# Folding the second feed-forward bias into the affine step and the hidden bias: boot loads, DVE and PE set-up, bias rows, and the feed-forward output product

A Trainium2 kernel in raw Bass, reviewed for correctness before it was run.

## The reference

~~~python
import numpy as np
import jax
import jax.numpy as jnp
def _softmax(x, axis=-1):
    return jax.nn.softmax(x, axis=axis)
def _gelu(x):
    return jax.nn.gelu(x, approximate=True)
def _silu(x):
    return jax.nn.silu(x)
def _sigmoid(x):
    return jax.nn.sigmoid(x)
def _layernorm(x, axis=-1, eps=1e-05):
    m = jnp.mean(x, axis=axis, keepdims=True)
    v = jnp.var(x, axis=axis, keepdims=True)
    return (x - m) / jnp.sqrt(v + eps)
def _scatter_add(tgt, idx, src, axis=0):
    return tgt.at[idx].add(src)
def _segment_sum(src, seg, n):
    return jax.ops.segment_sum(src, seg, n)
kernel_name = 'mk_gnn_preln_d2_gnn_r64_707eb5'
def setup_inputs(seed: int=0):
    np.random.seed(seed)
    _w = jnp.asarray
    def _rec_inputs():
        import jax
        import jax.numpy as jnp
        _gk = jax.random.key(seed)
        x = -0.0005121 + 1.001 * jax.random.normal(jax.random.fold_in(_gk, 1), (100000, 32), jnp.float32)
        src = jax.random.randint(jax.random.fold_in(_gk, 2), (50000,), 0, 100000, jnp.int32)
        dst = jnp.minimum((100000 * jax.random.uniform(jax.random.fold_in(_gk, 3), (50000,)) ** 2.0).astype(jnp.int32), 99999)
        _o = jnp.argsort(dst, stable=True)
        src = src[_o]
        dst = dst[_o]
        edge_attr_2 = jax.random.uniform(jax.random.fold_in(_gk, 11), (50000, 2), jnp.float32, 0.0, 1)
        return (x, src, dst, edge_attr_2)
    x, src, dst, edge_attr_2 = _rec_inputs()
    def _L0_gnn_setup():
        import jax, jax.numpy as jnp
        import numpy as np
        N_NODES = 100000
        N_EDGES = 50000
        IN_CH = 32
        OUT_CH = 32
        DIM = 2
        KSIZE = 3
        def _basis(pseudo):
            p = jnp.clip(pseudo, 0.0, 1.0)
            grid = jnp.linspace(0.0, 1.0, KSIZE, dtype=p.dtype)
            dist = jnp.abs(p[:, :, None] - grid[None, None, :])
            b = jnp.maximum(1.0 - dist * (KSIZE - 1), 0.0)
            basis = jnp.einsum('ea,eb->eab', b[:, 0], b[:, 1])
            return basis.reshape(p.shape[0], -1)
        key = jax.random.key(seed)
        k1, k2, k3, k4, k5, k6 = jax.random.split(key, 6)
        x = jax.random.normal(k1, (N_NODES, IN_CH), dtype=jnp.float32)
        pseudo = jax.random.uniform(k2, (N_EDGES, DIM), dtype=jnp.float32)
        weight = jax.random.normal(k3, (KSIZE * KSIZE, IN_CH, OUT_CH), dtype=jnp.float32) / np.sqrt(IN_CH)
        root_w = jax.random.normal(k4, (OUT_CH, IN_CH), dtype=jnp.float32) / np.sqrt(IN_CH)
        root_b = jax.random.normal(k5, (OUT_CH,), dtype=jnp.float32) * 0.01
        edge_index = jax.random.randint(k6, (2, N_EDGES), 0, N_NODES, dtype=jnp.int64)
        return {'x': x, 'pseudo': pseudo, 'weight': weight, 'root_w': root_w, 'root_b': root_b, 'edge_index': edge_index}
    _L0_gnn_all = _L0_gnn_setup()
    _L0_gnn_in = {k: v for k, v in _L0_gnn_all.items() if k in ('weight', 'root_w', 'root_b')}
    del _L0_gnn_all
    def _L1_gnn_setup():
        import jax, jax.numpy as jnp
        import numpy as np
        H, C = (8, 32)
        N, E = (100000, 25000)
        NEG_SLOPE = 0.2
        LN_EPS = 1e-05
        def layer_norm(x, g, b):
            mu = jnp.mean(x, axis=-1, keepdims=True)
            var = jnp.mean((x - mu) ** 2, axis=-1, keepdims=True)
            return (x - mu) * jax.lax.rsqrt(var + LN_EPS) * g + b
        def gat_conv(x, edge_index, W_gat, att_src, att_dst, bias_gat):
            n = x.shape[0]
            loops = jnp.arange(n, dtype=edge_index.dtype)
            ei = jnp.concatenate([edge_index, jnp.stack([loops, loops])], axis=1)
            src, dst = (ei[0], ei[1])
            xp = (x @ W_gat).reshape(n, H, C)
            a_src = jnp.einsum('nhc,hc->nh', xp, att_src)
            a_dst = jnp.einsum('nhc,hc->nh', xp, att_dst)
            alpha = jax.nn.leaky_relu(a_src[src] + a_dst[dst], NEG_SLOPE)
            m = jax.ops.segment_max(alpha, dst, num_segments=n)
            ea = jnp.exp(alpha - m[dst])
            denom = jax.ops.segment_sum(ea, dst, num_segments=n)
            attn = ea / (denom[dst] + 1e-16)
            msg = xp[src] * attn[..., None]
            out = jax.ops.segment_sum(msg, dst, num_segments=n)
            return out.mean(axis=1) + bias_gat
        key = jax.random.key(seed)
        ks = jax.random.split(key, 8)
        x = jax.random.normal(ks[0], (N, C), dtype=jnp.float32)
        edge_index = jax.random.randint(ks[1], (2, E), 0, N, dtype=jnp.int64)
        s = 1.0 / np.sqrt(C)
        W_gat = jax.random.normal(ks[2], (C, H * C), dtype=jnp.float32) * s
        att_src = jax.random.normal(ks[3], (H, C), dtype=jnp.float32) * s
        att_dst = jax.random.normal(ks[4], (H, C), dtype=jnp.float32) * s
        bias_gat = jnp.zeros((C,), jnp.float32)
        w1 = jax.random.normal(ks[5], (C, 128), dtype=jnp.float32) * s
        b1 = jnp.zeros((128,), jnp.float32)
        w2 = jax.random.normal(ks[6], (128, C), dtype=jnp.float32) / np.sqrt(128)
        b2 = jnp.zeros((C,), jnp.float32)
        g1 = jnp.ones((C,), jnp.float32)
        be1 = jnp.zeros((C,), jnp.float32)
        g2 = jnp.ones((C,), jnp.float32)
        be2 = jnp.zeros((C,), jnp.float32)
        return dict(x=x, edge_index=edge_index, W_gat=W_gat, att_src=att_src, att_dst=att_dst, bias_gat=bias_gat, w1=w1, b1=b1, w2=w2, b2=b2, g1=g1, be1=be1, g2=g2, be2=be2)
    _L1_gnn_all = _L1_gnn_setup()
    _L1_gnn_in = {k: v for k, v in _L1_gnn_all.items() if k in ('W_gat', 'att_src', 'att_dst', 'bias_gat', 'w1', 'b1', 'w2', 'b2', 'g1', 'be1', 'g2', 'be2')}
    del _L1_gnn_all
    return {'x': x, 'src': src, 'dst': dst, 'edge_attr_2': edge_attr_2, 'L0_gnn_weight': _L0_gnn_in['weight'], 'L0_gnn_root_w': _L0_gnn_in['root_w'], 'L0_gnn_root_b': _L0_gnn_in['root_b'], 'L1_gnn_W_gat': _L1_gnn_in['W_gat'], 'L1_gnn_att_src': _L1_gnn_in['att_src'], 'L1_gnn_att_dst': _L1_gnn_in['att_dst'], 'L1_gnn_bias_gat': _L1_gnn_in['bias_gat'], 'L1_gnn_w1': _L1_gnn_in['w1'], 'L1_gnn_b1': _L1_gnn_in['b1'], 'L1_gnn_w2': _L1_gnn_in['w2'], 'L1_gnn_b2': _L1_gnn_in['b2'], 'L1_gnn_g1': _L1_gnn_in['g1'], 'L1_gnn_be1': _L1_gnn_in['be1'], 'L1_gnn_g2': _L1_gnn_in['g2'], 'L1_gnn_be2': _L1_gnn_in['be2']}
def reference(x, src, dst, edge_attr_2, L0_gnn_weight, L0_gnn_root_w, L0_gnn_root_b, L1_gnn_W_gat, L1_gnn_att_src, L1_gnn_att_dst, L1_gnn_bias_gat, L1_gnn_w1, L1_gnn_b1, L1_gnn_w2, L1_gnn_b2, L1_gnn_g1, L1_gnn_be1, L1_gnn_g2, L1_gnn_be2):
    import jax
    import jax.numpy as jnp
    def _L0_gnn_ref(x, pseudo, weight, root_w, root_b, edge_index):
        import jax, jax.numpy as jnp
        import numpy as np
        N_NODES = 100000
        N_EDGES = 50000
        IN_CH = 32
        OUT_CH = 32
        DIM = 2
        KSIZE = 3
        def _basis(pseudo):
            p = jnp.clip(pseudo, 0.0, 1.0)
            grid = jnp.linspace(0.0, 1.0, KSIZE, dtype=p.dtype)
            dist = jnp.abs(p[:, :, None] - grid[None, None, :])
            b = jnp.maximum(1.0 - dist * (KSIZE - 1), 0.0)
            basis = jnp.einsum('ea,eb->eab', b[:, 0], b[:, 1])
            return basis.reshape(p.shape[0], -1)
        row, col = (edge_index[0], edge_index[1])
        basis = _basis(pseudo)
        messages = jnp.einsum('ek,ei,kio->eo', basis, x[row], weight)
        out = jnp.zeros((x.shape[0], weight.shape[2]), dtype=x.dtype).at[col].add(messages)
        degree = jnp.zeros((x.shape[0],), dtype=x.dtype).at[col].add(jnp.ones_like(col, dtype=x.dtype))
        out = out / jnp.maximum(degree, 1.0)[:, None]
        out = out + x @ root_w.T + root_b
        return out
    def _L1_gnn_ref(x, edge_index, W_gat, att_src, att_dst, bias_gat, w1, b1, w2, b2, g1, be1, g2, be2):
        import jax, jax.numpy as jnp
        import numpy as np
        H, C = (8, 32)
        N, E = (100000, 25000)
        NEG_SLOPE = 0.2
        LN_EPS = 1e-05
        def layer_norm(x, g, b):
            mu = jnp.mean(x, axis=-1, keepdims=True)
            var = jnp.mean((x - mu) ** 2, axis=-1, keepdims=True)
            return (x - mu) * jax.lax.rsqrt(var + LN_EPS) * g + b
        def gat_conv(x, edge_index, W_gat, att_src, att_dst, bias_gat):
            n = x.shape[0]
            loops = jnp.arange(n, dtype=edge_index.dtype)
            ei = jnp.concatenate([edge_index, jnp.stack([loops, loops])], axis=1)
            src, dst = (ei[0], ei[1])
            xp = (x @ W_gat).reshape(n, H, C)
            a_src = jnp.einsum('nhc,hc->nh', xp, att_src)
            a_dst = jnp.einsum('nhc,hc->nh', xp, att_dst)
            alpha = jax.nn.leaky_relu(a_src[src] + a_dst[dst], NEG_SLOPE)
            m = jax.ops.segment_max(alpha, dst, num_segments=n)
            ea = jnp.exp(alpha - m[dst])
            denom = jax.ops.segment_sum(ea, dst, num_segments=n)
            attn = ea / (denom[dst] + 1e-16)
            msg = xp[src] * attn[..., None]
            out = jax.ops.segment_sum(msg, dst, num_segments=n)
            return out.mean(axis=1) + bias_gat
        h = gat_conv(x, edge_index, W_gat, att_src, att_dst, bias_gat)
        h = layer_norm(h + x, g1, be1)
        ff = jax.nn.relu(h @ w1 + b1) @ w2 + b2
        return layer_norm(ff + h, g2, be2)
    edge_index = jnp.stack([src, dst])
    h = jnp.maximum(_layernorm(x, axis=-1), 0.0)
    x = x + _L0_gnn_ref(h, edge_attr_2, L0_gnn_weight, L0_gnn_root_w, L0_gnn_root_b, edge_index)
    h = jnp.maximum(_layernorm(x, axis=-1), 0.0)
    x = x + _L1_gnn_ref(h, edge_index, L1_gnn_W_gat, L1_gnn_att_src, L1_gnn_att_dst, L1_gnn_bias_gat, L1_gnn_w1, L1_gnn_b1, L1_gnn_w2, L1_gnn_b2, L1_gnn_g1, L1_gnn_be1, L1_gnn_g2, L1_gnn_be2)
    return x
_drawn_inputs = setup_inputs
def setup_inputs(seed=0):
    import zlib
    import numpy as np
    out = dict(_drawn_inputs(seed))
    spreads = {'L1_gnn_bias_gat': (0.0, 0.1),
     'L1_gnn_b1': (0.0, 0.375),
     'L1_gnn_b2': (0.0, 0.1),
     'L1_gnn_g1': (1.0, 0.2),
     'L1_gnn_be1': (0.0, 0.1),
     'L1_gnn_g2': (1.0, 0.2),
     'L1_gnn_be2': (0.0, 0.1)}
    factors = {'L0_gnn_root_b': 6.909, 'L1_gnn_att_src': 3.348, 'L1_gnn_att_dst': 8.0}
    for name, (base, spread) in spreads.items():
        noise = np.random.default_rng([zlib.crc32(name.encode()), seed]).standard_normal(out[name].shape)
        drawn = base * np.exp(spread * noise) if base else spread * noise
        out[name] = jnp.asarray(drawn.astype(out[name].dtype))
    for name, factor in factors.items():
        out[name] = (out[name] * factor).astype(out[name].dtype)
    return out
~~~

## The kernel before

This version passed the check below.

Parts that the change does not touch are left out, as marked.

~~~python
import concourse.bass as bass
from concourse import mybir
from concourse.alu_op_type import AluOpType as ALU
from contextlib import ExitStack
F32 = mybir.dt.float32
I32 = mybir.dt.int32
ACT = mybir.ActivationFunctionType
AX = mybir.AxisListType
N, E, F, H, HID, KS = 100000, 50000, 32, 8, 128, 9
P = 125
TN = N // P
NB, NJ, CE = 5, 5, 16
SE = NJ * CE
TE = NB * SE
NC = NB * NJ
CN = TN // NC
W = CE * F
G = CE // 4
GF = 4 * F
WT = G * P
EPS = 1e-5
SLOPE = 0.2
ROWS = 128
DMAS = 16 * CE
N_BOOT = 6 * 4 + 2 + 2 + 2 + 3
HALVES = 2 * NJ
UNIT_AT = (0, 1, 3, 4, 6, 7, 9)
NU = len(UNIT_AT)
SLOTS = 2 * NJ
UD = NB * (SLOTS - NU)
assert NB * SLOTS * CE == TN and UD + 2 <= NC
D_SLOTS = (7, 8, 9, 6)
CREDIT = 4
EARLY = 2
E1 = EARLY * P * SE
JOIN_AT = NJ * EARLY
X_FROM = JOIN_AT + 4
Y_FROM = X_FROM + NJ + 1
FIRST_JOIN, SECOND_JOIN = (2, 3), (6, 7)
X_END = (4, 5, 8, 9, 10)
class Uses:
    def __init__(self, depth=1):
        self.depth, self.base, self.n = depth, 0, 0
    def next(self):
        self.at = self.base + self.n
        self.room = self.at + CREDIT - min(self.n, self.depth - 1)
# ... lines 47 to 57 left out
DIFF_T = (0, 3, 0, 3, 0)
EARLY_T = (3, 4)
NORMED = (2, 0)
HE = (0, 3, 4, 0, 3)
B_USES = dict(t=3 * NU + 5 * NJ, c=3 * NU + 4 * NJ, f=4 * NU, n=3 * NU + 2 * NJ)
def node_stages(starts, waves, w):
    at = {}
    for stage, lag in (("n3", 2), ("n2", 1), ("n1", 0)):
        for u, start in enumerate(starts):
            if (start + lag) % waves == w:
                at[stage] = (u, start + lag >= waves)
# ... lines 69 to 73 left out
LAST_TURN = [NB if k < min(D_SLOTS) else max(turns_of(u) for u in range(UD) if slot_of(u) == k) for k in range(SLOTS)]
def wave(w):
# ... lines 76 to 82 left out
    return at
def turn(h, first=False, last=False):
    at = node_stages(UNIT_AT, HALVES, h)
    for stage, lag in ((("e3", 1), ("e1", 0)) if h % 2 == 0 else (("e4", 1), ("e2", 0))):
        at[stage] = ((h // 2 - lag) % NJ, h // 2 < lag)
    return {stage: (n, back) for stage, (n, back) in at.items() if not (first and back or last and not back)}
def gnn_program(nc, x, src, dst, edge_attr, w0, root_w, root_b, w_gat, att_src, att_dst, bias_gat,
                w1, b1, w2, b2, g1, be1, g2, be2, out):
    x1_table = nc.dram_tensor("x1_table", [N, F], F32, kind="Internal").ap()
    x1_plain = nc.dram_tensor("x1_plain", [P, TN * F], F32, kind="Internal").ap()
    x1_dst = nc.dram_tensor("x1_dst", [NC, P, W], F32, kind="Internal").ap()
    base_dst = nc.dram_tensor("base_dst", [NC, P, W], F32, kind="Internal").ap()
# ... lines 95 to 98 left out
    with ExitStack() as ctx:
        sb = lambda name, shape, dt=F32: ctx.enter_context(nc.sbuf_tensor(name, shape, dt))
        ps = lambda name: ctx.enter_context(nc.psum_tensor(name, [128, 512], F32))
        sem = lambda name: ctx.enter_context(nc.semaphore(name))
# ... lines 103 to 118 left out
        basis = region2[:, 0:TE * KS]
        products = region2[:, TE * KS:TE * KS + 2 * KS * GF]
        w0_bd = region2[:, 5904:5904 + KS * GF]
        w0_in = products[:, 0:KS * GF]
        attr = region1[:, 0:800]
        hats = region1[:, 800:3200]
# ... lines 125 to 128 left out
        dst_i = region1[:, 7800:7800 + TE].bitcast(I32)
        dst_f = region1[:, 8200:8200 + TE]
        att = region1[:, 8600:8600 + 2 * H * F].rearrange("p (k c) -> p k c", k=2)
        gat = region1[:, 9200:9200 + H * F]
        ring = sb("ring", [128, NJ, W])
        index = sb("index", [128, NJ, CE], I32)
        index_out = sb("index_out", [128, NJ, CE], I32)
        nodes = sb("nodes", [128, NJ, 2 * W])
        xT = sb("xT", [128, 3, WT]); hT = sb("hT", [128, 5, WT])
        sq = sb("sq", [128, 4, W]); hrow = sb("hrow", [128, 4, W])
        var = sb("var", [128, 5, CE]); std = sb("std", [128, 5, CE]); rstd = sb("rstd", [128, 5, CE])
        hid = sb("hid", [128, 4, WT])
        ident = sb("ident", [128, 128]); ident_bias = sb("ident_bias", [128, 128]); center = sb("center", [128, GF])
        root_bd = sb("root_bd", [128, GF])
        gat_bd = sb("gat_bd", [128, H * GF])
        base_bd = sb("base_bd", [128, GF])
        att_vec = sb("att_vec", [128, 2 * H])
        att_bd = sb("att_bd", [128, 4, 2 * H]); src_bd = sb("src_bd", [128, 4, H])
        w1_q = sb("w1_q", [128, 4, HID]); w2_c = sb("w2_c", [128, F])
        cols = sb("cols", [128, 8])
        ones = sb("ones", [128, 128])
        bias_row = sb("bias_row", [128, 2, W])
        g2_b = sb("g2_b", [128, F]); be2_b = sb("be2_b", [128, F])
        cont = sb("cont", [128, TE]); cont_next = sb("cont_next", [128, TE])
        head = sb("head", [128, TE]); tail = sb("tail", [128, TE])
        degree = sb("degree", [128, TE])
        scatter_to = sb("scatter_to", [128, TE], I32)
        row_cont = sb("row_cont", [33, NB * P]); row_pass = sb("row_pass", [33, NB * P])
        row_pass_back = sb("row_pass_back", [33, NB * P])
        tails = sb("tails", [128, 2 * NB * (F + 1)]); tails_row = sb("tails_row", [33, 1 + P])
        carry_in = sb("carry_in", [33, P]); carry_row = sb("carry_row", [128, P]); carry_last = sb("carry_last", [33, 1])
        carry = sb("carry", [128, 2 * NB * (F + 1)])
        next_i = sb("next_i", [128, NB], I32)
        a_ends, a_in = region2[0:F + 1, 0:1 + 2 * NB * P], region2[0:F + 1, 1280:1280 + NB * P]
        a_carry = region2[0:F + 1, 1920:1920 + NB * P], region2[0:F + 1, 2560:2560 + NB * P]
        def row_values(n):
            r, at = n * P, 10240
            parts = []
            for size in (1 + 2 * r, r + 1, r, r + 1, r):
                parts.append(region2[0:H, at:at + size])
                at += size
            assert at <= 12500
            return parts[0], (parts[1], parts[2]), (parts[3], parts[4])
        T = [ps(f"T{i}") for i in range(2)]
        C = [ps(f"C{i}") for i in range(2)]
        V = [ps(f"V{i}") for i in range(4)]
        VE = [V[0], V[1], T[1]]
# ... lines 176 to 214 left out
        squares = lambda k: unit(sq, k) if k < 4 else unit(spare, 0)
        normed = lambda k: unit(hrow, k) if k < 4 else unit(spare, 1)
        summed = unit(spare, 2)
        place = lambda k: nodes[0:P, k // 2, k % 2 * W:(k % 2 + 1) * W]
        BOOT = 0
        @block.sync
        def _(sp):
            n = [0]
            def load(to, frm, done=None, **kw):
                sp.dma_start(to, frm, **kw).then_inc(done or boot_dma, 16)
                n[0] += done is None
# ... lines 226 to 230 left out
            sp.dma_start(ring[P:ROWS, :, :].rearrange("a j (s f) -> a (j s) f", f=F),
                         root_b.rearrange("(a b f) -> a b f", a=1, b=1).to_broadcast([ROWS - P, NJ * CE, F])).then_inc(root_b_in, 16)
            sp.wait_ge(index_set, 2)
            for j in range(NJ):
                index_load(src, 0, j, None)
            load(dst_i[0:P, :].rearrange("p (b s) -> p b s", b=NB), edge_slots(dst), edges_in)
            load(attr[0:P, :].rearrange("p (b s) -> p b s", b=NB), edge_attr.rearrange("(b p s) a -> p b (s a)", b=NB, p=P), edges_in)
            for j in range(NJ):
                sp.dma_start(nodes[0:P, j, :], x_rows[:, j * 2 * W:(j + 1) * 2 * W]).then_inc(nodes_in[j], 16)
            sp.wait_ge(boot_dve, 1)
            ends = dst.rearrange("(c s) -> s c", s=SE)
            load(row_i[0:1, 0:NB * P], ends[0:1, :], ends_in, allow_slow_non_contiguous=True)
            load(row_i[0:1, NB * P:2 * NB * P], ends[SE - 1:SE, :], ends_in, allow_slow_non_contiguous=True)
            first = ends[0, :].rearrange("(b p) -> p b", b=NB)
            load(next_i[0:P - 1, :], first[1:P, :], ends_in, allow_slow_non_contiguous=True)
            load(next_i[P - 1:P, 0:NB - 1], first[0:1, 1:NB], ends_in, allow_slow_non_contiguous=True)
            load(last_i[0:P, :], dst[E1 - 1:E1].rearrange("(a f) -> a f", a=1).to_broadcast([P, 1]), ends_in)
            sp.wait_ge(boot_pool, 3)
            for t in range(4):
                q = slice(t * F, (t + 1) * F)
                load(w0_in[q, :].rearrange("f (k t o) -> f k t o", k=KS, t=4)[:, :, t, :], w0.rearrange("k f o -> f k o"))
                load(root_bd[q, q], root_w)
                load(gat[q, :], w_gat)
                load(w1_q[q, t, :], w1)
                load(cols[q, 1:2], g1.rearrange("(f a) -> f a", a=1))
                load(cols[q, 2:3], be1.rearrange("(f a) -> f a", a=1))
            load(cols[:, 0:1], b1.rearrange("(f a) -> f a", a=1))
            load(w2_c[:, :], w2)
            for k, v in enumerate((att_src, att_dst)):
                load(att[:, k, :], v.rearrange("(a h) f -> a (h f)", a=1).to_broadcast([128, H * F]))
            for k, v in enumerate((g2, be2)):
                load((g2_b, be2_b)[k][0:P, :], v.rearrange("(a f) -> a f", a=1).to_broadcast([P, F]))
            for k, v in enumerate((bias_gat, b2)):
                load(bias_row[0:1, k, 0:F], v.rearrange("(a f) -> a f", a=1))
            load(nodes[P:P + 1, :, :].rearrange("a j (s f) -> a (j s) f", f=F),
                 root_b.rearrange("(a b f) -> a b f", a=1, b=1).to_broadcast([1, NJ * 2 * CE, F]))
            assert n[0] == N_BOOT, n[0]
            def a_chunk(b, j, more):
                c = b * NJ + j
                index_load(src if more else dst, b + 1 if more else 0, j, (b + 1) * DMAS)
                sp.wait_ge(nodes_ready, c + 1)
                for to in (x1_rows, x1_plain):
                    sp.dma_start(to[:, bass.ds(c * 2 * W, 2 * W)], nodes[0:P, j, :]).then_inc(nodes_out[j], 16)
                if more:
                    sp.wait_ge(nodes_out[j], (b + 1) * 32)
                    sp.dma_start(nodes[0:P, j, :], x_rows[:, bass.ds((c + NJ) * 2 * W, 2 * W)]).then_inc(nodes_in[j], 16)
            sp.wait_ge(boot_dve, 2)
            with sp.Fori(0, NB - 1) as b:
                for j in range(NJ):
                    a_chunk(b, j, True)
            for j in range(NJ):
                a_chunk(NB - 1, j, False)
            sp.dma_start(region1[P:ROWS, :], x_rows[0:ROWS - P, 0:TE * F]).then_inc(surplus_in, 16)
            def unit_load(u, k):
                sp.dma_start(place(k), x1_plain[:, bass.ds(u * W, W)]).then_inc(unit_in[k], 16)
# ... lines 286 to 319 left out
            for h in range(HALVES):
                b_turn(NB - 1, h, turn(h), False)
            for h in range(2):
                b_turn(NB, h, turn(h, last=True), False)
            def e_load(c, j):
                sp.dma_start(nodes[0:P, j, 0:W], x1_dst[bass.ds(c, 1), :, :].rearrange("a p w -> (a p) w")).then_inc(nodes_in[j], 16)
# ... lines 326 to 362 left out
        def _(pool):
            pool.memset(ident[:, :], 0.0).then_inc(boot_pe, 1)
            pool.memset(w0_in, 0.0).then_inc(boot_pool, 1)
            pool.memset(root_bd[:, :], 0.0).then_inc(boot_pool, 1)
            pool.memset(w1_q[:, :, :], 0.0).then_inc(boot_pool, 1)
            pool.wait_ge(boot_pe, 1)
            pool.affine_select(out=ident[:, :], in_=ident[:, :], compare_op=ALU.not_equal, fill=1.0, base=0,
# ... lines 370 to 375 left out
            def gather(table, j):
                pool.sem_inc(cleared, 1)
                for s in range(CE):
                    pool.indirect_dma_start(
                        out=ring[0:ROWS, j, s * F:(s + 1) * F], out_offset=None, in_=table,
                        in_offset=bass.IndirectOffsetOnAxis(ap=index[0:ROWS, j, s:s + 1], axis=0),
                        bounds_check=last_row, oob_is_err=False).then_inc(ring_dma[j], 16)
            def gather_phase(table, phase, used):
                with pool.Fori(0, NB) as b:
# ... lines 385 to 394 left out
            def scatter_x1(c, j):
                pool.wait_ge(x1_ready, c + 1)
                pool.sem_inc(cleared, 1)
                for s in range(CE):
                    pool.indirect_dma_start(
                        out=x1_table[:, :], out_offset=bass.IndirectOffsetOnAxis(ap=index_out[0:ROWS, j, s:s + 1], axis=0),
                        in_=rows_out[0:ROWS, j, s * F:(s + 1) * F], in_offset=None,
                        bounds_check=last_row, oob_is_err=False).then_inc(rows_landed[j], 16)
            for j in range(NJ):
                gather_dst(0, j)
# ... lines 405 to 418 left out
            for c in range(NC):
                pool.wait_ge(ring_filled, c + 1)
                pool.sem_inc(cleared, 1)
                for s in range(CE):
                    e = c * CE + s
                    pool.indirect_dma_start(
                        out=out[:, :], out_offset=bass.IndirectOffsetOnAxis(ap=scatter_to[0:ROWS, e:e + 1], axis=0),
                        in_=diff[0:ROWS, e * F:(e + 1) * F], in_offset=None,
                        bounds_check=last_row, oob_is_err=False).then_inc(ring_dma[c % NJ], 16)
        @block.tensor
        def _(pe):
            tq, cq, vq, fq = Uses(2), Uses(2), Uses(3), Uses(4)
            mm = nc.tensor.matmul
            pe.sem_inc(ring_used, NJ)
            def transpose(rows, then=None):
                at, bank = tq.next()
                pe.wait_ge(t_done, tq.room)
                for g in range(G):
                    i = nc.tensor.transpose(T[bank][:, g * P:(g + 1) * P], rows[:, g * GF:(g + 1) * GF], ident[0:P, 0:P])
                    i.then_inc(t_ready, 1) if g == G - 1 else None
                return at
            def product(cols_T, right, n=GF, bias=None, plus=None, t_at=None, frees=None):
                at, bank = cq.next()
                pe.wait_ge(c_done, cq.room)
                if t_at is not None:
                    pe.wait_ge(t_done, t_at + 1 + CREDIT)
                if bias is not None:
                    mm(C[bank][0:P, :], ones[:, 0:P], bias_row[:, bias, :], start=True, stop=True, skip_group_check=True)
                if plus is not None:
                    mm(C[bank][0:P, :], ident_bias[0:P + 1, 0:P], plus, start=True, stop=True, skip_group_check=True)
                for g in range(G):
                    i = mm(C[bank][0:P, g * n:(g + 1) * n], cols_T[:, g * P:(g + 1) * P], right,
                           start=bias is None and plus is None, stop=True, skip_group_check=True)
                    if g == 0 and frees is not None:
                        i.then_inc(frees, 1)
                i.then_inc(c_ready, 1)
                return at
            pe.wait_ge(boot_pool, 6)
            pe.wait_ge(boot_dve, 2)
            for m in range(2):
                for q, (lo, hi) in enumerate(((0, 4 * P), (4 * P, NB * P))):
                    to = V[1][0:33, m * 128:m * 128 + P] if q else V[2 * m][0:33, 0:4 * P]
                    mm(to, ones[0:1, 0:33], row_s[0:1, m * NB * P + lo:m * NB * P + hi],
                       start=True, stop=True).then_inc(boot_pe, 1)
            pe.wait_ge(boot_dma, 16 * N_BOOT)
            nc.tensor.transpose(V[3][:, 256:256 + GF], root_bd[:, :], ident[:, :]).then_inc(boot_pe, 1)
            pe.wait_ge(t_done, CREDIT)
            def hidden(nT, quarters=range(4)):
                for t in quarters:
                    at, bank = fq.next()
                    pe.wait_ge(f_done, fq.room)
                    mm(V[4 - fq.depth + bank][:, 0:WT], w1_q[:, t, :], nT, start=True, stop=True).then_inc(f_ready, 1)
            def back_product(nT):
                at, bank = cq.next()
                pe.wait_ge(c_done, cq.room)
                mm(C[bank][0:P, :], ones[:, 0:P], bias_row[:, 1, :], start=True, stop=True, skip_group_check=True)
                for g in range(G):
                    mm(C[bank][0:P, g * GF:(g + 1) * GF], nT[:, g * P:(g + 1) * P], center[:, :], start=False, stop=True, skip_group_check=True)
                for t in range(4):
                    pe.wait_ge(f_done, fq.at - 3 + t + 1 + CREDIT)
                    for g in range(G):
                        i = mm(C[bank][0:P, (4 * g + t) * F:(4 * g + t + 1) * F], hid[:, t, g * P:(g + 1) * P], w2_c[:, :],
                               start=False, stop=True, skip_group_check=True)
                i.then_inc(c_ready, 1)
            def to_T(cols_T, right, t_at, bias=None, plus=None):
                at, bank = tq.next()
                pe.wait_ge(t_done, tq.room)
                pe.wait_ge(t_done, t_at + 1 + CREDIT)
                if plus is not None:
                    mm(T[bank][0:P, :], ident_bias[0:P + 1, 0:P], plus, start=True, stop=True, skip_group_check=True)
                else:
                    mm(T[bank][0:P, :], ones[:, 0:P], bias_row[:, bias, :], start=True, stop=True, skip_group_check=True)
                for g in range(G):
                    i = mm(T[bank][0:P, g * GF:(g + 1) * GF], cols_T[:, g * P:(g + 1) * P], right, start=False, stop=True, skip_group_check=True)
                i.then_inc(t_ready, 1)
            def values(j, g, pieces):
                for q in pieces:
                    at, bank = vq.next()
                    pe.wait_ge(v_done, vq.room)
                    mm(V[bank][0:P, 0:KS * F], hT[:, HE[j], g * P:(g + 1) * P], w0_bd[:, q * KS * F:(q + 1) * KS * F],
                       start=True, stop=True).then_inc(v_ready, 1)
            st_t, st = {}, {}
            def a_wave(jx, jh, jv, b):
                h, old = {}, st_t.get("h0")
                def rows_T(k):
                    if jh is not None:
                        pe.wait_ge(c_done, st[k] + 1 + CREDIT)
                        h[k] = transpose(unit(hrow, k))
                def center_rows(k):
                    if jx is not None:
# ... lines 509 to 514 left out
                def centred(k, t):
                    if jx is not None:
                        st[k] = product(xT[:, k, :], center[:, :], t_at=t, frees=ring_used if k == 0 else None)
                def dense(k):
                    if jh is not None:
# ... lines 520 to 540 left out
                if jh is not None:
                    st_t["h0"] = h[0]
            def a_block(b, first, last=False):
                for w in range(2 if last else NJ):
                    if first and w == 1:
# ... lines 546 to 814 left out
        def _(act):
# ... lines 816 to 829 left out
            def root(k):
                at, _ = nq.next()
                act.wait_ge(var_ready, at + 1)
                nc.scalar.activation(unit(std, k), unit(var, k), ACT.Sqrt, scale=1.0 / F, bias=cols[0:P, 3:4]).then_inc(std_ready, 1)
            def hidden(quarters=range(4)):
                for t in quarters:
                    at, bank = fq.next()
                    act.wait_ge(f_ready, at + 1)
                    nc.scalar.activation(hid[:, t, :], V[4 - fq.depth + bank][:, 0:WT], ACT.Relu, bias=cols[:, 0:1]).then_inc(f_done, 1)
            def affine():
                evac(xT[:, 2, :], func=ACT.Identity, scale=cols[:, 1:2], bias=cols[:, 2:3])
            def a_wave(jx, jh):
# ... lines 842 to 852 left out
                if x: square(2)
            def a_block(first, last=False):
                for w in range(2 if last else NJ):
                    a_wave(None if last else w, None if first and w == 0 or last and w == 1 else (w - 1) % NJ)
# ... lines 857 to 1038 left out
        def _(dve):
            v = nc.vector
            steps = Uses()
            R = NB * P
# ... lines 1043 to 1050 left out
            v.memset(index_out[96:ROWS, :, :], N).then_inc(index_set, 1)
            v.memset(region2[96:ROWS, 5904 + KS * GF:2 * H * TE + NJ * W], 0.0)
            dve.sem_inc(c_done, CREDIT)
            dve.sem_inc(v_done, CREDIT)
            dve.sem_inc(msgs_done, CREDIT)
            v.memset(cols[:, 3:4], EPS)
            v.memset(bias_row[:, :, :], 0.0)
            v.memset(next_i[:, :], -1).then_inc(boot_dve, 1)
            for a, value in ((ones, 1.0), (gat_bd, 0.0), (center, 0.0), (att_bd, 0.0), (src_bd, 0.0),
                             (cont, 0.0), (cont_next, 0.0), (row_cont, 0.0), (row_pass, 0.0),
                             (row_pass_back, 0.0), (tails_row, 0.0), (carry_last, 0.0), (tails, 0.0), (carry_row, 0.0)):
                i = v.memset(a[:, :] if len(a.shape) == 2 else a[:, :, :], value)
            step(i)
            for t in range(4):
                q = slice(t * F, (t + 1) * F)
                i = v.memset(center[q, q], 1.0 / F)
            step(i)
            dve.wait_ge(boot_pool, 6)
            step(v.tensor_tensor(center[:, :], ident[:, :], center[:, :], ALU.subtract))
            dve.wait_ge(ends_in, 80)
            v.tensor_copy(row_s, row_i[0:1, :]).then_inc(boot_dve, 1)
# ... lines 1072 to 1076 left out
            v.tensor_scalar(of(0), u, -2.0, 1.0, ALU.mult, ALU.add)
            v.tensor_scalar(of(1), u, 0.5, None, ALU.subtract)
            step(v.tensor_scalar(of(2), u, 1.0, 2.0, ALU.subtract, ALU.mult))
            v.tensor_scalar(of(0), of(0), 0.0, None, ALU.max)
            v.tensor_scalar(of(2), of(2), 1.0, 0.0, ALU.add, ALU.max)
# ... lines 1082 to 1092 left out
            v.tensor_tensor(blocks(cont_next)[:, :, 0:SE - 1], *same, ALU.is_equal)
            v.tensor_tensor(blocks(head), d, d[:, :, 0:1].to_broadcast([P, NB, SE]), ALU.is_equal)
            v.tensor_tensor(blocks(tail), d, d[:, :, SE - 1:SE].to_broadcast([P, NB, SE]), ALU.is_equal)
            nxt, on, past = hrow[0:P, 0, 0:NB], hrow[0:P, 1, 0:TE], hrow[0:P, 2, 0:TE]
            v.tensor_copy(nxt, next_i[0:P, :])
            step(v.tensor_copy(past, scatter_to[0:P, :]))
            step(v.tensor_copy(on, cont_next[0:P, :]))
            step(v.tensor_tensor(on.rearrange("p (b s) -> p b s", b=NB)[:, :, SE - 1], d[:, :, SE - 1], nxt, ALU.is_equal))
            step(v.tensor_tensor(past, past, dst_f[0:P, :], ALU.subtract))
            step(v.tensor_tensor(past, past, on, ALU.mult))
            step(v.tensor_tensor(past, past, dst_f[0:P, :], ALU.add))
            v.tensor_copy(scatter_to[0:P, :], past)
            last = hrow[0:P, 3, 0:1]
            step(v.tensor_copy(last, last_i[0:P, :]))
            v.tensor_tensor(open_end[0:P, :], dst_f[0:P, 0:EARLY * SE], last.to_broadcast([P, EARLY * SE]), ALU.is_equal)
            dve.wait_ge(boot_pe, 5)
            for m in range(2):
                v.tensor_copy(row_f[:, m * NB * P:m * NB * P + 4 * P], V[2 * m][0:33, 0:4 * P])
                i = v.tensor_copy(row_f[:, m * NB * P + 4 * P:(m + 1) * NB * P], V[1][0:33, m * 128:m * 128 + P])
            step(i)
            v.tensor_tensor(row_cont[:, 1:R], row_f[:, 1:R], row_f[:, R:2 * R - 1], ALU.is_equal)
            step(v.tensor_tensor(whole, row_f[:, 0:R], row_f[:, R:2 * R], ALU.is_equal))
            v.tensor_tensor(row_pass[:, 1:R], row_cont[:, 1:R], whole[:, 0:R - 1], ALU.mult)
            v.tensor_tensor(row_pass_back[:, 0:R - 1], row_cont[:, 1:R], whole[:, 1:R], ALU.mult)
            dve.wait_ge(boot_dma, 16 * N_BOOT)
            dve.wait_ge(boot_pe, 6)
            v.tensor_copy(w0_bd.rearrange("p (t o k) -> p t o k", t=4, k=KS), w0_in.rearrange("p (k t o) -> p t o k", k=KS, t=4))
            step(v.tensor_copy(root_bd[:, :], V[3][:, 256:256 + GF]))
            v.tensor_copy(cont_a[:, 0:TE], cont[0:P, :])
            step(v.memset(cont_a[:, TE:TE + 1], 0.0))
            dve.sem_inc(boot_dve, 2)
            def spread(k):
                at, _ = nq.next()
                dve.wait_ge(sq_ready, at + 1)
                v.tensor_reduce(unit(var, k), slots(squares(k)), AX.X, ALU.add).then_inc(var_ready, 1)
                return at
            def scale_of(k, at):
                dve.wait_ge(std_ready, at + 1)
                step(v.reciprocal(unit(rstd, k), unit(std, k)))
            def bank_ready():
                at, bank = cq.next()
                dve.wait_ge(c_ready, at + 1)
                return at, C[bank][0:P, :]
            def relu_rows(k, at):
                _, rows = bank_ready()
                scale_of(k, at)
                v.scalar_tensor_tensor(out=slots(normed(k)), in0=slots(rows), scalar=0.0, in1=wide(unit(rstd, k)),
                                       op0=ALU.max, op1=ALU.mult).then_inc(c_done, 1)
            def rows_over_std(k, at):
                at_c, rows = bank_ready()
                scale_of(k, at)
                v.tensor_tensor(slots(unit(hrow, k)), slots(rows), wide(unit(rstd, k)), ALU.mult).then_inc(c_done, 1)
                return at_c
            def scan_block(rows, b, on):
# ... lines 1147 to 1153 left out
            def total_block(b):
                here = slice(b * SE, (b + 1) * SE)
                feature = msgs[0:P, :].rearrange("p (t f) -> p t f", f=F)[:, here, :]
                on = cont_a[:, b * SE + 1:(b + 1) * SE + 1]
                step(v.scalar_tensor_tensor(out=feature, in0=on.unsqueeze(2).to_broadcast([P, SE, F]), scalar=-1.0, in1=feature,
                                            op0=ALU.add, op1=ALU.mult))
                for f in range(F):
                    i = v.tensor_tensor_scan(feature[:, ::-1, f], on[:, ::-1], feature[:, ::-1, f], 0.0, ALU.mult, ALU.add)
                step(i)
            def make_weights():
                tmp = hrow[:, 3, 0:H * F]
                heads = lambda a: a.rearrange("p (h f) -> p h f", f=F)
                for k in range(2):
                    step(v.tensor_tensor(tmp, gat[:, :], att[:, k, :], ALU.mult))
                    step(v.tensor_reduce(att_vec[:, k * H:(k + 1) * H], heads(tmp), AX.X, ALU.add))
                for t in range(4):
                    q = slice(t * F, (t + 1) * F)
                    v.tensor_copy(att_bd[q, t, :], att_vec[q, :])
                    v.tensor_copy(src_bd[q, t, :], att_vec[q, 0:H])
                mean = hrow[:, 3, H * F:H * F + H]
                step(v.tensor_reduce(mean, heads(gat[:, :]), AX.X, ALU.add))
                step(v.tensor_scalar(mean, mean, 1.0 / F, None, ALU.mult))
                step(v.tensor_tensor(heads(tmp), heads(gat[:, :]), mean.unsqueeze(2).to_broadcast([128, H, F]), ALU.subtract))
                for t in range(4):
                    q = slice(t * F, (t + 1) * F)
                    i = v.tensor_scalar(gat_bd[q, :].rearrange("p (t o h) -> p t h o", h=H, t=4)[:, t, :, :], heads(hrow[q, 3, 0:H * F]),
                                        1.0 / H, None, ALU.mult)
                step(i)
                step(v.tensor_reduce(base_bd[:, :], gat_bd[:, :].rearrange("p (c h) -> p c h", h=H), AX.X, ALU.add))
                v.tensor_tensor(base_bd[:, :], base_bd[:, :], center[:, :], ALU.add)
                m1 = hrow[:, 3, 300:301]
                step(v.tensor_reduce(m1, w2_c[:, :], AX.X, ALU.add))
                step(v.tensor_scalar(m1, m1, 1.0 / F, None, ALU.mult))
                v.tensor_tensor(w2_c[:, :], w2_c[:, :], m1.to_broadcast([128, F]), ALU.subtract)
                for k in range(2):
                    m2 = hrow[0:1, 3, 301 + k:302 + k]
                    step(v.tensor_reduce(m2, bias_row[0:1, k, 0:F], AX.X, ALU.add))
                    step(v.tensor_scalar(m2, m2, 1.0 / F, None, ALU.mult))
                    step(v.tensor_tensor(bias_row[0:1, k, 0:F], bias_row[0:1, k, 0:F], m2.to_broadcast([1, F]), ALU.subtract))
                for k in range(2):
                    i = v.tensor_copy(bias_row[0:1, k, F:W].rearrange("p (s f) -> p s f", f=F),
                                      bias_row[0:1, k, 0:F].unsqueeze(1).to_broadcast([1, CE - 1, F]))
            def a_wave(x, cv):
                pending = []
                def products_of(g):
                    rq.next()
                    dve.wait_ge(msgs_done, rq.room)
                    for q in range(4):
                        at, bank = vq.next()
                        dve.wait_ge(v_ready, at + 1)
                        to = (g % 2) * KS * GF + q * KS * F
                        v.tensor_tensor(products[0:P, to:to + KS * F].rearrange("p (o k) -> p o k", k=KS),
                                        V[bank][0:P, 0:KS * F].rearrange("p (o k) -> p o k", k=KS),
                                        basis[0:P, bass.ds((cv * CE + 4 * g + q) * KS, KS)].unsqueeze(1).to_broadcast([P, F, KS]),
                                        ALU.mult).then_inc(v_done, 1)
                    pending.append((g, at))
                def sum_of():
                    g, at = pending.pop(0)
                    dve.wait_ge(v_done, at + 1 + CREDIT)
                    v.tensor_reduce(msgs[0:P, bass.ds(cv * W + g * GF, GF)],
                                    products[0:P, (g % 2) * KS * GF:(g % 2 + 1) * KS * GF].rearrange("p (c k) -> p c k", k=KS),
                                    AX.X, ALU.add).then_inc(msgs_done, 1)
                back = cv is not None
                if back: products_of(0)
# ... lines 1218 to 1225 left out
                if x: relu_rows(2, at)
            def a_block(b, first, last=False):
                for w in range(2 if last else NJ):
                    a_wave(not last, None if first and w < 2 else b * NJ + w - 2)
# ... lines 1230 to 1237 left out
            for b in range(1, NB):
                a_block(b, False)
                cq.restart(); vq.restart(); rq.restart()
            a_block(NB, False, True)
            by_block = lambda a: a[0:P, :].rearrange("p (b s) -> p b s", b=NB)
            row_ends = tails[0:P, :].rearrange("p (d b f) -> p d b f", d=2, f=F + 1)
            row_carry = carry[0:P, :].rearrange("p (d b f) -> p d b f", d=2, f=F + 1)
            by_row = msgs[0:P, :].rearrange("p (b s f) -> p b s f", b=NB, f=F)
            step(v.tensor_tensor_scan(degree[0:P, :], cont[0:P, :], ones[0:P, 0:1].to_broadcast([P, TE]), 0.0, ALU.mult, ALU.add))
            step(v.tensor_tensor_scan(degree[0:P, ::-1], cont_next[0:P, ::-1], degree[0:P, ::-1], 0.0, ALU.mult, ALU.max))
            v.memset(a_ends[:, 0:1], 0.0)
            v.memset(a_in[:, R - 1:R], 0.0)
            for d, s in enumerate((SE - 1, 0)):
                v.tensor_copy(row_ends[:, d, :, 0:F], by_row[:, :, s, :])
                i = v.tensor_copy(row_ends[:, d, :, F], by_block(degree)[:, :, s])
# ... lines 1253 to 1271 left out
            def finish_rows(x1_part, to, at, signal):
# ... lines 1273 to 1275 left out
                step(v.tensor_tensor(slots(unit(hrow, 3)), slots(unit(hrow, 3)), g2_b[0:P, :].unsqueeze(1).to_broadcast([P, CE, F]), ALU.mult))
                v.tensor_tensor(to, x1_part, unit(hrow, 3), ALU.add).then_inc(signal, 1)
            heads_of = lambda a: a[0:P, :].rearrange("p (t h) -> p t h", h=H)
            def logits_dst(c):
# ... lines 1280 to 1333 left out
            STEPS = 4 * NU + NJ * (1 + 5 + 1 + 2)
# ... lines 1335 to 1387 left out
            def below_max(lo, n):
                for k in range(2):
                    half = slice(4 * k, 4 * k + 4)
                    v.tensor_tensor(slots_of(beta, lo, n)[:, :, half], slots_of(beta, lo, n)[:, :, half], slots_of(self_logit, lo, n)[:, :, half],
                                    ALU.subtract).then_inc(exp_in, 1)
            def denominators(lo, n, exps):
                for h in range(H):
# ... lines 1395 to 1416 left out
            def x_sum(c, pending):
                g, at = pending.pop(0)
                dve.wait_ge(v_done, at + 1 + CREDIT)
                v.tensor_reduce(diff[0:P, c * W + g * GF:c * W + (g + 1) * GF],
                                weighted[0:P, (g % 2) * H * GF:(g % 2 + 1) * H * GF].rearrange("p (c h) -> p c h", h=H),
                                AX.X, ALU.add).then_inc(msgs_done, 1)
            def x_tail(b):
                feature = scan_block(diff, b, cont if b < EARLY else cont_e)
# ... lines 1425 to 1435 left out
            def y_sum(y, j):
# ... lines 1437 to 1442 left out
                dve.wait_ge(nodes_in[j], NB * 16 + (y + 1) * 32)
                v.tensor_tensor(unit(hrow, 1), unit(hrow, 1), nodes[0:P, j, W:2 * W], ALU.add).then_inc(sum_ready, 1)
            def y_norm(k, at):
                scale_of(2, at)
                v.tensor_tensor(slots(unit(hrow, k)), slots(unit(hrow, 1)), wide(unit(rstd, 2)), ALU.mult).then_inc(row_ready, 1)
            def y_finish(y, j, at):
                c = y * NJ + j
# ... lines 1450 to 1635 left out
_INS = ["x", "src", "dst", "edge_attr_2", "L0_gnn_weight", "L0_gnn_root_w", "L0_gnn_root_b", "L1_gnn_W_gat",
        "L1_gnn_att_src", "L1_gnn_att_dst", "L1_gnn_bias_gat", "L1_gnn_w1", "L1_gnn_b1", "L1_gnn_w2", "L1_gnn_b2",
        "L1_gnn_g1", "L1_gnn_be1", "L1_gnn_g2", "L1_gnn_be2"]
def kernel(**inputs):
# ... lines 1640 to 1644 left out
    for name in _INS:
        a = np.ascontiguousarray(inputs[name])
        arrays[f"in_{name}"] = a
        args.append(nc.dram_tensor(f"in_{name}", a.shape, mybir.dt.from_np(a.dtype), kind="ExternalInput").ap())
    out = nc.dram_tensor("out_rows", (N, F), F32, kind="ExternalOutput").ap()
# ... lines 1650 to 1653 left out
~~~

## The change

The change removes one full-bank bias matmul per unit from the feed-forward output product. `b2` is added to the layer-norm shift once at boot, so the residual rows already carry it. `w1`ᵀ`b2` is subtracted from `b1`, so the hidden pre-activations stay the same. With no bias matmul left to open the bank, the four residual products through `center` open it themselves, and `bias_row` shrinks to the single row for `bias_gat`.

~~~diff
--- before.py
+++ after.py
@@ -21,9 +21,9 @@
 EPS = 1e-5
 SLOPE = 0.2
 ROWS = 128
 DMAS = 16 * CE
-N_BOOT = 6 * 4 + 2 + 2 + 2 + 3
+N_BOOT = 7 * 4 + 2 + 2 + 2 + 1 + 1
 HALVES = 2 * NJ
 UNIT_AT = (0, 1, 3, 4, 6, 7, 9)
 NU = len(UNIT_AT)
 SLOTS = 2 * NJ
@@ -146,9 +146,9 @@
         att_bd = sb("att_bd", [128, 4, 2 * H]); src_bd = sb("src_bd", [128, 4, H])
         w1_q = sb("w1_q", [128, 4, HID]); w2_c = sb("w2_c", [128, F])
         cols = sb("cols", [128, 8])
         ones = sb("ones", [128, 128])
-        bias_row = sb("bias_row", [128, 2, W])
+        bias_row = sb("bias_row", [128, 1, W])
         g2_b = sb("g2_b", [128, F]); be2_b = sb("be2_b", [128, F])
         cont = sb("cont", [128, TE]); cont_next = sb("cont_next", [128, TE])
         head = sb("head", [128, TE]); tail = sb("tail", [128, TE])
         degree = sb("degree", [128, TE])
@@ -253,16 +253,16 @@
                 load(gat[q, :], w_gat)
                 load(w1_q[q, t, :], w1)
                 load(cols[q, 1:2], g1.rearrange("(f a) -> f a", a=1))
                 load(cols[q, 2:3], be1.rearrange("(f a) -> f a", a=1))
+                load(cols[q, 4:5], b2.rearrange("(f a) -> f a", a=1))
             load(cols[:, 0:1], b1.rearrange("(f a) -> f a", a=1))
             load(w2_c[:, :], w2)
             for k, v in enumerate((att_src, att_dst)):
                 load(att[:, k, :], v.rearrange("(a h) f -> a (h f)", a=1).to_broadcast([128, H * F]))
             for k, v in enumerate((g2, be2)):
                 load((g2_b, be2_b)[k][0:P, :], v.rearrange("(a f) -> a f", a=1).to_broadcast([P, F]))
-            for k, v in enumerate((bias_gat, b2)):
-                load(bias_row[0:1, k, 0:F], v.rearrange("(a f) -> a f", a=1))
+            load(bias_row[0:1, 0, 0:F], bias_gat.rearrange("(a f) -> a f", a=1))
             load(nodes[P:P + 1, :, :].rearrange("a j (s f) -> a (j s) f", f=F),
                  root_b.rearrange("(a b f) -> a b f", a=1, b=1).to_broadcast([1, NJ * 2 * CE, F]))
             assert n[0] == N_BOOT, n[0]
             def a_chunk(b, j, more):
@@ -460,8 +460,9 @@
                     to = V[1][0:33, m * 128:m * 128 + P] if q else V[2 * m][0:33, 0:4 * P]
                     mm(to, ones[0:1, 0:33], row_s[0:1, m * NB * P + lo:m * NB * P + hi],
                        start=True, stop=True).then_inc(boot_pe, 1)
             pe.wait_ge(boot_dma, 16 * N_BOOT)
+            mm(V[3][:, 256 + GF:257 + GF], w1_q[:, 0, :], cols[:, 4:5], start=True, stop=True)
             nc.tensor.transpose(V[3][:, 256:256 + GF], root_bd[:, :], ident[:, :]).then_inc(boot_pe, 1)
             pe.wait_ge(t_done, CREDIT)
             def hidden(nT, quarters=range(4)):
                 for t in quarters:
@@ -470,11 +471,10 @@
                     mm(V[4 - fq.depth + bank][:, 0:WT], w1_q[:, t, :], nT, start=True, stop=True).then_inc(f_ready, 1)
             def back_product(nT):
                 at, bank = cq.next()
                 pe.wait_ge(c_done, cq.room)
-                mm(C[bank][0:P, :], ones[:, 0:P], bias_row[:, 1, :], start=True, stop=True, skip_group_check=True)
                 for g in range(G):
-                    mm(C[bank][0:P, g * GF:(g + 1) * GF], nT[:, g * P:(g + 1) * P], center[:, :], start=False, stop=True, skip_group_check=True)
+                    mm(C[bank][0:P, g * GF:(g + 1) * GF], nT[:, g * P:(g + 1) * P], center[:, :], start=True, stop=True, skip_group_check=True)
                 for t in range(4):
                     pe.wait_ge(f_done, fq.at - 3 + t + 1 + CREDIT)
                     for g in range(G):
                         i = mm(C[bank][0:P, (4 * g + t) * F:(4 * g + t + 1) * F], hid[:, t, g * P:(g + 1) * P], w2_c[:, :],
@@ -1116,8 +1116,10 @@
             v.tensor_tensor(row_pass_back[:, 0:R - 1], row_cont[:, 1:R], whole[:, 1:R], ALU.mult)
             dve.wait_ge(boot_dma, 16 * N_BOOT)
             dve.wait_ge(boot_pe, 6)
             v.tensor_copy(w0_bd.rearrange("p (t o k) -> p t o k", t=4, k=KS), w0_in.rearrange("p (k t o) -> p t o k", k=KS, t=4))
+            v.tensor_tensor(cols[:, 0:1], cols[:, 0:1], V[3][:, 256 + GF:257 + GF], ALU.subtract)
+            v.tensor_tensor(cols[:, 2:3], cols[:, 2:3], cols[:, 4:5], ALU.add)
             step(v.tensor_copy(root_bd[:, :], V[3][:, 256:256 + GF]))
             v.tensor_copy(cont_a[:, 0:TE], cont[0:P, :])
             step(v.memset(cont_a[:, TE:TE + 1], 0.0))
             dve.sem_inc(boot_dve, 2)
@@ -1184,16 +1186,14 @@
                 m1 = hrow[:, 3, 300:301]
                 step(v.tensor_reduce(m1, w2_c[:, :], AX.X, ALU.add))
                 step(v.tensor_scalar(m1, m1, 1.0 / F, None, ALU.mult))
                 v.tensor_tensor(w2_c[:, :], w2_c[:, :], m1.to_broadcast([128, F]), ALU.subtract)
-                for k in range(2):
-                    m2 = hrow[0:1, 3, 301 + k:302 + k]
-                    step(v.tensor_reduce(m2, bias_row[0:1, k, 0:F], AX.X, ALU.add))
-                    step(v.tensor_scalar(m2, m2, 1.0 / F, None, ALU.mult))
-                    step(v.tensor_tensor(bias_row[0:1, k, 0:F], bias_row[0:1, k, 0:F], m2.to_broadcast([1, F]), ALU.subtract))
-                for k in range(2):
-                    i = v.tensor_copy(bias_row[0:1, k, F:W].rearrange("p (s f) -> p s f", f=F),
-                                      bias_row[0:1, k, 0:F].unsqueeze(1).to_broadcast([1, CE - 1, F]))
+                m2 = hrow[0:1, 3, 301:302]
+                step(v.tensor_reduce(m2, bias_row[0:1, 0, 0:F], AX.X, ALU.add))
+                step(v.tensor_scalar(m2, m2, 1.0 / F, None, ALU.mult))
+                step(v.tensor_tensor(bias_row[0:1, 0, 0:F], bias_row[0:1, 0, 0:F], m2.to_broadcast([1, F]), ALU.subtract))
+                v.tensor_copy(bias_row[0:1, 0, F:W].rearrange("p (s f) -> p s f", f=F),
+                              bias_row[0:1, 0, 0:F].unsqueeze(1).to_broadcast([1, CE - 1, F]))
             def a_wave(x, cv):
                 pending = []
                 def products_of(g):
                     rq.next()
~~~

## The check

The check is the build for the chip, then a run in the instruction-level simulator with its race detector on. The run must end, and the outputs must be finite and agree with the reference within bounds. The ways it can end:

A. it passes
B. a data race: two accesses to the same memory (SBUF, PSUM or DRAM) that nothing orders, a PSUM bank conflict among them
C. a semaphore race: a wait that different increments can meet, or an increment or clear that is not ordered with a wait and can change what the wait sees
D. deadlock or hang: instructions wait on each other for ever, whether the build finds the cycle, the simulator stops, or the run times out
E. NaN or inf turns up in an output or on the way
F. wrong values: finite, but they differ from the reference by more than the check allows
G. a read of memory that was never written or still holds another tile's data, or an access out of bounds
H. the build refuses the kernel: no space, an operand or instruction that the hardware rules do not allow, or a check of the builder such as low-precision accumulation
I. the chip stops the program with an error

## The review, before the run

**Algebra.** With h' = h + b2, the value h'·w1 + (b1 − w1ᵀb2) equals h·w1 + b1. The sum relu(...)·w2 + h' therefore equals ff + h. The new matmul uses `w1_q[:, 0, :]`, which holds `w1` in rows 0–31 and the Pool memset's zeros elsewhere. `cols[:, 4:5]` is loaded for all four quarters, so every contraction row is defined. Safe.

**Boot counts.** There are 7·4 loads in the quarter loop, 2 for `cols[:, 0:1]` and `w2_c`, 2 for `att`, 2 for `g2`/`be2`, 1 for `bias_row` and 1 for `nodes`. That makes 36, which matches `N_BOOT` and its assert. PE and DVE both wait for `16 * N_BOOT`. Safe.

**V[3] at boot.** The new matmul writes column 384 and the transpose writes columns 256–383. Both are on PE in order, and the transpose's increment takes `boot_pe` to 6. DVE waits for 6 before reading either. The transpose may clear the written-bit of column 384, but it leaves the data, and nothing accumulates there afterwards. Safe.

**cols.** DVE updates columns 0 and 2 after the load wait, while PE reads only column 4. The two updates come before `step(v.tensor_copy(root_bd...))` and `sem_inc(boot_dve, 2)`. ACT's `affine` and `hidden` come much later, behind chains through DVE and PE. Each DVE instruction takes at most one PSUM input. Safe.

**bias_row.** The visible uses of row 1 are gone: its load, its centring, its copy across the slots and the matmul in `back_product`. The other visible users take `bias` as a parameter. A leftover row-1 call in the omitted lines would fail at build, but that is unlikely. The step chain for `m2` is kept for row 0.

**back_product.** This place deserves the least trust. Before, one matmul over `C[bank][0:P, :]`, all 512 columns, had `start=True`. Everything after it had `start=False`, so every column's written-bit was set and everything added.

Now each of the four residual matmuls has `start=True`, on `g * GF:(g + 1) * GF`. The Trainium skill's PSUM page says a start matmul clears the written-bits of the whole 2 KiB bank over the quadrants it writes, not only those of its own columns. The output covers 125 partitions, so all four quadrants are affected. One bank is 512 fp32 columns, which is exactly the four groups.

Tracing the bits:
- g=0 sets columns 0–127.
- g=1 clears the bank and sets 128–255.
- g=2 clears the bank and sets 256–383.
- g=3 clears the bank and sets 384–511.

The data of groups 0–2 is still in PSUM, but their bits are clear.

The `w2_c` matmuls then run with `start=False` on `(4 * g + t) * F`. Each 32-column slot is written once. For g=3 the bit is set and the product adds to the residual. For g=0, 1 and 2 the bit is clear, so the product overwrites the residual. Slots 0–11 of every 16 then hold only relu(...)·w2, and slots 12–15 hold the right sum.

`skip_group_check=True` on these matmuls keeps the group check from objecting. No wait or other matmul on the C bank restores the bits.

The several `start=True` matmuls in `product` do not vouch for this. When it has neither bias nor `plus`, nothing accumulates afterwards, and cleared bits do no harm to a read.

**Size of the error.** The layer norm then runs on relu(...)·w2 instead of ff + h for three quarters of the slots in each unit. This product has nonzero variance and `EPS` is added before the square root, so the result stays finite. The error is of order one times `g2`, far above rounding.

**Other synchronisation.** The `c_done` room, the `f_done` waits and the single `c_ready` increment are unchanged. One matmul fewer changes no count, so a deadlock or race is unlikely. The one escape is a simulator that clears bits only for the columns a start matmul writes.

Chances: A 9%, B 2%, C 1%, D 1%, E 1%, F 82%, G 1%, H 3%, I 0%.

Forecast: F

## The result

The version gave wrong values.

~~~text
output 0 (100000, 32): relative error 3.782e-01 (under 2e-2 is asked for); farthest at (22394, 3): 1.068861722946167 for 8.060674667358398
~~~

## The repair

A later version passed the same check. Against the failing version:

~~~diff
--- before.py
+++ after.py
@@ -467,19 +467,19 @@
             def hidden(nT, quarters=range(4)):
                 for t in quarters:
                     at, bank = fq.next()
                     pe.wait_ge(f_done, fq.room)
                     mm(V[4 - fq.depth + bank][:, 0:WT], w1_q[:, t, :], nT, start=True, stop=True).then_inc(f_ready, 1)
             def back_product(nT):
                 at, bank = cq.next()
                 pe.wait_ge(c_done, cq.room)
                 for g in range(G):
-                    mm(C[bank][0:P, g * GF:(g + 1) * GF], nT[:, g * P:(g + 1) * P], center[:, :], start=True, stop=True, skip_group_check=True)
+                    mm(C[bank][0:P, g * GF:(g + 1) * GF], nT[:, g * P:(g + 1) * P], center[:, :], start=g == 0, stop=True, skip_group_check=True)
                 for t in range(4):
                     pe.wait_ge(f_done, fq.at - 3 + t + 1 + CREDIT)
                     for g in range(G):
                         i = mm(C[bank][0:P, (4 * g + t) * F:(4 * g + t + 1) * F], hid[:, t, g * P:(g + 1) * P], w2_c[:, :],
                                start=False, stop=True, skip_group_check=True)
                 i.then_inc(c_ready, 1)
             def to_T(cols_T, right, t_at, bias=None, plus=None):
                 at, bank = tq.next()
                 pe.wait_ge(t_done, tq.room)
~~~

## Why

The fault is in `back_product`. The residual matmuls became `mm(C[bank][0:P, g * GF:(g + 1) * GF], ..., center[:, :], start=True, ...)`, while the `w2_c` matmuls that follow kept `start=False`.

`C[bank]` is a `[128, 512]` fp32 tensor, which is one 2 KiB bank. The four groups g = 0..3 each fill 128 of its 512 columns. The Trainium skill's page "PSUM — Partial Sum Buffer" states that a matmul which opens a group clears the written-bits over the whole bank for every 32-partition quadrant it writes. The data stays. An output of 125 partitions touches all four quadrants.

The order of events in one call is:
- g = 0 clears the bank and sets columns 0–127.
- g = 1 clears the bank and sets 128–255.
- g = 2 clears the bank and sets 256–383.
- g = 3 clears the bank and sets 384–511.

The `w2_c` matmuls then write column block `(4 * g + t) * F`, each block once. In the g = 3 columns the bits are set, so the product is added to the residual. In columns 0–383 the bits are clear, so the product replaces the residual. Slots 0–11 of every 16 therefore leave as relu(...)·`w2_c` without the centred h + b2, and only slots 12–15 hold the full sum. Layer norm then runs on the wrong vector. The result is finite and wrong, as the message reports: `relative error 3.782e-01`.

In the version before, the bias matmul over `C[bank][0:P, :]` opened the bank. It set all 512 columns at once, and every later matmul had `start=False`. Removing it also removed the call's one opener, whose output covered all 512 columns.

The repair changes one expression, `start=True` to `start=g == 0`. Now g = 0 clears the bank and sets columns 0–127. Groups 1–3 find clear bits in their own disjoint columns, so they overwrite and set those bits. All 512 columns are set before the first `w2_c` matmul, which then adds everywhere. This cures the fault and does not merely silence the check: the sum computed is now the intended one.

Nothing else differs in the repair. The load count, the one-row `bias_row`, the boot matmul into `V[3]`, the `b1` and `be1` updates and the wait counts all stand unchanged in the passing version, so they have nothing to do with the failure.

The evidence does not settle the size 3.782e-01 by arithmetic. The row layout is in omitted lines, so the slot of the farthest element (22394, 3) cannot be confirmed. No per-slot error is shown.

## On a chip

Yes. The PSUM skill page reports, as measured on trn2, that an opening matmul clears the bits of the whole bank on the quadrants it touches and that a later non-opening matmul then overwrites, with no error raised. The chip would lose the same residuals silently; this version was not run on a chip.

## The review in hindsight

The review was right, in both the letter and the cause. The deciding step was to trace the written-bits group by group in `back_product`, instead of treating `start=True` as a property of the matmul's own columns. It also saw that the four opening matmuls in `product` prove nothing, because with neither `bias` nor `plus` nothing accumulates afterwards. That closed the most tempting argument for safety. Its prediction that slots 12–15 stay right and slots 0–11 lose the residual fits the one-word repair, though no per-slot output is shown. Its findings on the algebra, the load count of 36, `V[3]` and `cols` are borne out, since those lines stand in the version that passed. No real flaw is found.

## What to carry to other kernels

When a change removes the matmul that opened a PSUM bank, ask which later matmul opens it now and which bits are set when accumulation begins. Opening clears the whole bank on the quadrants written, so among groups open at once on the same quadrants of a bank a second opener loses the first group's partial sum. If the opener is kept on the first matmul issued there, check that the other groups use disjoint columns and write only quadrants that this opener wrote, so that their clear bits make them overwrite. Several openers on the same quadrants of one bank lose the data of any earlier group that is accumulated onto afterwards, so a working example without accumulation is no precedent. Where `skip_group_check=True` is set, as here, trace the bits by hand.
